# A change to a kernel

A Trainium2 kernel in Tile for eight cores. Each change is traced through the code before it is run; then its result is given, and at the end why.

## The inputs

From the reference program:

~~~python
kernel_name = 'mk_sandwich_d1_jaxref_r4_087db0'
_drawn_inputs = setup_float32
def setup_float32(seed: int=0):
    np.random.seed(seed)
    _w = jnp.asarray
    def _L0_attn_setup():
        import jax, jax.numpy as jnp
        import numpy as np
        N_EMBED = 512
        N_HEAD = 16
        HEAD_DIM = N_EMBED // N_HEAD
        def _rotate(x):
            x1, x2 = jnp.split(x, 2, axis=-1)
            return jnp.concatenate((-x2, x1), axis=-1)
        key = jax.random.key(0)
        k1, k2, k3 = jax.random.split(key, 3)
        B, T = (2, 512)
        x = jax.random.normal(k1, (B, T, N_EMBED), dtype=jnp.float32)
        w_attn = jax.random.normal(k2, ((N_HEAD + 2) * HEAD_DIM, N_EMBED), dtype=jnp.float32) * 0.02
        w_out = jax.random.normal(k3, (N_EMBED, N_EMBED), dtype=jnp.float32) * 0.02
        return {'x': x, 'w_attn': w_attn, 'w_out': w_out}
    _L0_attn_in = _L0_attn_setup()
    def _L0_ffn_setup():
        import jax, jax.numpy as jnp
        import numpy as np
        key = jax.random.key(0)
        k1, k2, k3, k4 = jax.random.split(key, 4)
        B, S, D_IN, D_OUT = (4, 1024, 512, 512)
        x = jax.random.normal(k1, (B, S, D_IN), dtype=jnp.float32)
        weight = jax.random.normal(k2, (D_OUT, D_IN), dtype=jnp.float32) * 0.02
        scale_weight = jax.random.uniform(k3, (D_OUT,), dtype=jnp.float32, minval=0.5, maxval=1.5)
        bias = jax.random.normal(k4, (D_OUT,), dtype=jnp.float32) * 0.02
        return {'x': x, 'weight': weight, 'scale_weight': scale_weight, 'bias': bias}
    _L0_ffn_in = _L0_ffn_setup()
    _d = {'L0_attn_x': _L0_attn_in['x'], 'L0_attn_w_attn': _L0_attn_in['w_attn'], 'L0_attn_w_out': _L0_attn_in['w_out'], 'L0_ffn_weight': _L0_ffn_in['weight'], 'L0_ffn_scale_weight': _L0_ffn_in['scale_weight'], 'L0_ffn_bias': _L0_ffn_in['bias']}
    _x0 = _d['L0_attn_x']
    _d['L0_attn_x'] = jax.random.normal(jax.random.fold_in(jax.random.key(0), 1), (1, 2048, 512), dtype=_x0.dtype)
    del _x0
    return _d
def setup_float32(seed=0):
    import zlib
    import numpy as np
    out = dict(_drawn_inputs(seed))
    spreads = {}
    factors = {}
    for name, (base, spread) in spreads.items():
        noise = np.random.default_rng([zlib.crc32(name.encode()), seed]).standard_normal(out[name].shape)
        drawn = base * np.exp(spread * noise) if base else spread * noise
        out[name] = jnp.asarray(drawn.astype(out[name].dtype))
    for name, factor in factors.items():
        out[name] = (out[name] * factor).astype(out[name].dtype)
    return out
def setup_inputs():
    return {k: jnp.asarray(v).astype(jnp.bfloat16) for k, v in setup_float32(0).items()}
~~~

## The kernel

This version passes the check below.

~~~python
import heapq
import numpy as np
import ml_dtypes
from concourse import mybir
import concourse.bass as bass
from concourse.libnrt import PhysicalAddress, get_dma_mask_from_physical, logical_to_physical_core_id
BF = mybir.dt.bfloat16
F32 = mybir.dt.float32
ACTF = mybir.ActivationFunctionType
ALU = mybir.AluOpType
ENG = mybir.EngineType
GROUPS = [list(range(8))]
PSUM = bass.MemoryType.PSUM
EPS = 1e-5
SCALE = 32.0 ** -0.5
CHUNKS = [(0, 0, 128), (1, 0, 64), (1, 64, 64)]
SLOW = [(0, 0, 128), (1, 0, 128)]
ALL = CHUNKS + SLOW
SAFE = 36.0
def input_shard_spec():
    return {"L0_attn_x": (None, ("core_a", "core_b", "hbm"), None)}
def _tables():
    d = 32
    pos = np.asarray(10000.0 ** ((-2.0 * np.arange(0, d, 2) - 1.0) / d), dtype=np.float32)
    ang = np.arange(2048, dtype=np.float32)[:, None] * pos[None, :]
    rot = np.concatenate((ang, ang), axis=-1)
    cos, sin = np.cos(rot), np.sin(rot)
    tab = np.stack([np.tile(cos.T, (4, 1)), np.tile(sin.T, (4, 1))])
    tab = tab.reshape(2, 128, 8, 2, 128).transpose(2, 1, 3, 0, 4).reshape(8, 128, 512)
    rm = np.zeros((128, 128), np.float32)
    for m in range(128):
        if m % 32 < 16:
            rm[m + 16, m] = -1.0
        else:
            rm[m - 16, m] = 1.0
    mats = np.concatenate([np.eye(128, dtype=np.float32), rm], axis=1)
    pair = []
    for nb in (2, 4):
        q = 128 // nb
        pair.append((np.arange(128)[:, None] % q == np.arange(128)[None, :] % q).astype(np.float32) / nb)
    bones = np.kron(np.eye(4, dtype=np.float32), np.ones((32, 32), np.float32))
    return (tab.astype(ml_dtypes.bfloat16), mats.astype(ml_dtypes.bfloat16), np.concatenate(pair, axis=1), bones.astype(ml_dtypes.bfloat16))
def kernel(tc, ins, outs):
    nc = tc.nc
    x = ins["L0_attn_x"]
    wa = ins["L0_attn_w_attn"]
    wo = ins["L0_attn_w_out"]
    wf = ins["L0_ffn_weight"]
    sw = ins["L0_ffn_scale_weight"]
    bi = ins["L0_ffn_bias"]
    out = outs[0]
    tab_np, mats_np, pair_np, bones_np = _tables()
    tab_d = nc.inline_tensor(tab_np, name="rope_tab")
    mats_d = nc.inline_tensor(mats_np, name="id_rot")
    bones_d = nc.inline_tensor(bones_np, name="bones")
    pair_d = nc.inline_tensor(pair_np, name="pairs")
    with (
        tc.tile_pool(name="sb", bufs=1) as sb,
        tc.tile_pool(name="wk", bufs=2) as wk,
        tc.tile_pool(name="ps", bufs=1, space=PSUM) as ps,
    ):
        every = sb.tile([128, 8, 320], BF, name="every")
        stats = sb.tile([128, 8, 2], F32, name="stats")
        rbs = [sb.tile([128, 8, 4 * qc], BF, name=f"rb{n}") for n, (_, _, qc) in enumerate(ALL)]
        with tc.collective(
            replica_groups=GROUPS,
            shared_outs=[every[:], stats[:]] + [rb[:] for rb in rbs],
            sems=2 + len(ALL),
        ) as cc:
            with tc.manual_schedule(engines={ENG.PE, ENG.Activation, ENG.DVE, ENG.Pool, ENG.SP}):
                _body(tc, nc, sb, wk, ps, cc, every, rbs, x, wa, wo, wf, sw, bi, out, tab_d, mats_d, pair_d, bones_d, stats)
def _body(tc, nc, sb, wk, ps, cc, every, rbs, x, wa, wo, wf, sw, bi, out, tab_d, mats_d, pair_d, bones_d, stats):
    xr = x[0]
    mats = sb.tile([128, 256], BF, name="mats")
    ident, rotm = mats[:, 0:128], mats[:, 128:256]
    xs = [sb.tile([128, 512], BF, name=f"xs{t}") for t in range(2)]
    wkv = sb.tile([64, 512], BF, name="wkv")
    wq = [sb.tile([128, 512], BF, name=f"wq{g}") for g in range(4)]
    tab = sb.tile([128, 2, 2, 128], BF, name="tab")
    pairm = sb.tile([128, 256], F32, name="pairm")
    won = sb.tile([128, 4, 512], BF, name="won")
    wfn = sb.tile([128, 4, 512], BF, name="wfn")
    swt = sb.tile([128, 4], BF, name="swt")
    ball = sb.tile([128, 512], BF, name="ball")
    ones = sb.tile([128, 32], BF, name="ones")
    nc.vector.memset(ones[:], 1.0)
    zero = sb.tile([128, 512], BF, name="zero")
    nc.vector.memset(zero[:], 0.0)
    epsc = sb.tile([128, 1], F32, name="epsc")
    nc.vector.memset(epsc[:], EPS)
    mhalf = sb.tile([128, 1], F32, name="mhalf")
    nc.vector.memset(mhalf[:], -0.5)
    mask = sb.tile([128, 2], F32, name="mask")
    for i in range(4):
        nc.vector.memset(mask[32 * i:32 * i + 32, 0:1], 1.0 - i % 2)
        nc.vector.memset(mask[32 * i:32 * i + 32, 1:2], float(i % 2))
    kz = [sb.tile([128, 16, 128], BF, name=f"kz{pr}") for pr in range(2)]
    vs = sb.tile([128, 16, 32], BF, name="vs")
    nc.sync.dma_start(out=xs[0][:], in_=xr[0:128, :])
    nc.scalar.dma_start(out=mats[:], in_=mats_d[:, :])
    nc.sync.dma_start(out=xs[1][:], in_=xr[128:256, :])
    nc.scalar.dma_start(out=wkv[:], in_=wa[512:576, :])
    nc.scalar.preload_act_table_set("natural_log_exp_and_others")
    for g in range(4):
        nc.sync.dma_start(out=wq[g][:], in_=wa[g * 128:(g + 1) * 128, :])
    pid = nc.gpsimd.partition_id()
    nc.gpsimd.dma_start(out=tab[:].rearrange("p a b c -> p (a b c)"), in_=tab_d[bass.ds(pid, 1)].rearrange("o p f -> (o p) f"))
    vpid = nc.vector.partition_id()
    nc.sync.dma_start(out=won[:], in_=wo.rearrange("(t p) i -> p t i", p=128))
    nc.sync.dma_start(out=wfn[:], in_=wf.rearrange("(t p) i -> p t i", p=128))
    nc.sync.dma_start(out=pairm[:], in_=pair_d[:, :])
    bones = sb.tile([128, 128], BF, name="bones")
    nc.sync.dma_start(out=bones[:], in_=bones_d[:, :])
    with nc.allow_non_contiguous_dma(reason="512 scale values, one per weight row"):
        nc.sync.dma_start(out=swt[:], in_=sw.rearrange("(t p) -> p t", p=128))
    nc.sync.dma_start(out=ball[:], in_=bi.rearrange("(o f) -> o f", o=1).to_broadcast([128, 512]))
    xes = {}
    for n, (t, qo, qc) in enumerate(CHUNKS):
        nb, W = 128 // qc, 4 * qc
        if nb == 1:
            xes[n] = xs[t]
            continue
        xe = sb.tile([128, W], BF, name=f"xe{n}")
        for cb in range(nb):
            nc.sync.dma_start(out=xe[cb * qc:(cb + 1) * qc, :], in_=xr[t * 128 + qo:t * 128 + qo + qc, cb * W:(cb + 1) * W])
        xes[n] = xe
    def misc(shape, dt, name):
        return ps.tile(shape, dt, name=name, tag="misc", bufs=2)
    def rsqrt_of(v, name):
        r = wk.tile([128, 1], F32, name=name)
        nc.gpsimd.tensor_tensor(r[:], v, mhalf[:], ALU.pow)
        return r
    def act_rsqrt(v, name):
        lg = wk.tile([128, 1], F32, name="lg")
        nc.scalar.activation(lg[:], v, ACTF.Ln, bias=epsc[:, 0:1])
        r = wk.tile([128, 1], F32, name=name)
        nc.scalar.activation(r[:], lg[:], ACTF.Exp, scale=-0.5)
        return r
    wqT = sb.tile([128, 4, 4, 128], BF, name="wqT")
    wkT = sb.tile([128, 4, 4, 32], BF, name="wkT")
    wvT = sb.tile([128, 4, 32], BF, name="wvT")
    xnT = sb.tile([128, 4, 256], BF, name="xnT")
    QT = sb.tile([128, 2, 4, 128], BF, name="QT")
    mine = sb.tile([128, 320], BF, name="mine")
    def ln_tile(t):
        st = wk.tile([128, 6], F32, name="st")
        nc.vector.bn_stats(st[:], xs[t][:])
        mv = sb.tile([128, 2], F32, name=f"xmv{t}")
        nc.vector.bn_aggr(mv[:], st[:])
        rs = act_rsqrt(mv[:, 1:2], "rs")
        return mv, rs
    def xn_tile(t, mv, rs):
        xn = wk.tile([128, 512], BF, name="xn")
        nc.vector.tensor_scalar(xn[:], xs[t][:], mv[:, 0:1], rs[:, 0:1], ALU.subtract, ALU.mult)
        return xn
    def spin(m, w=None):
        w = misc([128, 512], F32, "spin") if w is None else w
        for _ in range(m):
            nc.tensor.matmul(w[:], zero[:, 0:128], zero[:], start=True, stop=True)
    def xT_tile(t, xn):
        px = misc([128, 4, 128], BF, "px")
        for c in range(4):
            nc.tensor.transpose(px[:, c, :], xn[:, c * 128:(c + 1) * 128], ident)
        nc.vector.tensor_copy(xnT[:, :, t * 128:(t + 1) * 128], px[:])
    def xt(t, c):
        return xnT[:, c, t * 128:(t + 1) * 128]
    def wq_T(g, pw, eng):
        for c in range(4):
            nc.tensor.transpose(pw[:, c, :], wq[g][:, c * 128:(c + 1) * 128], ident)
        if eng:
            nc.vector.tensor_copy(wqT[:, g], pw)
        else:
            nc.scalar.copy(wqT[:, g], pw)
    def k_mm(t, kv):
        for c in range(4):
            nc.tensor.matmul(kv[:, 0:128], wkT[:, c].rearrange("p r d -> p (r d)"), xt(t, c), start=c == 0, stop=c == 3)
    def v_mm(t, kv):
        for c in range(4):
            nc.tensor.matmul(kv[:, 256:288], xt(t, c), wvT[:, c], start=c == 0, stop=c == 3)
    def k_copy(kv):
        ka = wk.tile([128, 128], BF, name="ka")
        nc.scalar.copy(ka[:], kv[:, 0:128])
        return ka
    def k_rot(t, kv, ka):
        nc.tensor.matmul(kv[:, 128:256], rotm, ka[:], start=True, stop=True)
        nc.scalar.copy(mine[:, 256 + t * 32:288 + t * 32], kv[:, 256:288])
        cos, sin = tab[:, t, 0, :], tab[:, t, 1, :]
        k1 = wk.tile([128, 128], BF, name="k1")
        k2 = wk.tile([128, 128], BF, name="k2")
        nc.vector.tensor_tensor(k1[:], ka[:], cos, ALU.mult)
        nc.vector.tensor_tensor(k2[:], kv[:, 128:256], sin, ALU.mult)
        nc.vector.tensor_tensor(mine[:, t * 128:(t + 1) * 128], k1[:], k2[:], ALU.add)
    def q_mm(t, qp, gs):
        for g in gs:
            for c in range(4):
                nc.tensor.matmul(qp[:, g * 128:(g + 1) * 128], wqT[:, g, c, :], xt(t, c), start=c == 0, stop=c == 3)
    def q_copy(qp, gs, on_act):
        n = len(gs)
        qa = wk.tile([128, n, 128], BF, name="qa")
        src = qp[:, gs[0] * 128:(gs[-1] + 1) * 128].rearrange("p (g q) -> p g q", g=n)
        if on_act:
            nc.scalar.copy(qa[:], src)
        else:
            nc.vector.tensor_copy(qa[:], src)
        return qa
    def q_rot(t, qr, qa, gs):
        n = len(gs)
        qr = qr[:, gs[0] * 128:(gs[-1] + 1) * 128]
        nc.tensor.matmul(qr, rotm, qa[:].rearrange("p g q -> p (g q)"), start=True, stop=True)
        q1 = wk.tile([128, n, 128], BF, name="q1")
        q2 = wk.tile([128, n, 128], BF, name="q2")
        cb = tab[:, t, 0, :].unsqueeze(1).to_broadcast([128, n, 128])
        sbc = tab[:, t, 1, :].unsqueeze(1).to_broadcast([128, n, 128])
        nc.vector.tensor_tensor(q1[:], qa[:], cb, ALU.mult)
        nc.vector.tensor_tensor(q2[:], qr.rearrange("p (g q) -> p g q", g=n), sbc, ALU.mult)
        nc.vector.tensor_tensor(QT[:, t, gs[0]:gs[-1] + 1, :], q1[:], q2[:], ALU.add)
    def kT(kb, pr, ii):
        return kz[pr][64 * ii:64 * ii + 64, kb, :]
    def vv(kb):
        return vs[:, kb, :]
    def spread(j, src):
        kk = src[:, 0:256].rearrange("p (b k) -> p b k", b=2)
        for pr in range(2):
            nc.vector.tensor_scalar(kz[pr][:, 2 * j:2 * j + 2, :], kk, mask[:, pr:pr + 1], None, ALU.mult)
        nc.vector.tensor_copy(vs[:, 2 * j:2 * j + 2, :], src[:, 256:320].rearrange("p (b d) -> p b d", b=2))
    bankA = ps.tile([128, 512], F32, name="bankA", tag="bankA", bufs=1)
    bankB = ps.tile([128, 512], F32, name="bankB", tag="bankB", bufs=1)
    spin(7)
    l0 = ln_tile(0)
    pk = misc([128, 4, 64], BF, "pk")
    for c in range(4):
        nc.tensor.transpose(pk[:, c, :], wkv[:, c * 128:(c + 1) * 128], ident[0:64, 0:64])
    nc.scalar.copy(wkT[:], pk[:, :, 0:32].unsqueeze(2).to_broadcast([128, 4, 4, 32]))
    nc.scalar.copy(wvT[:], pk[:, :, 32:64])
    l1 = ln_tile(1)
    xn0 = xn_tile(0, *l0)
    pw0 = ps.tile([128, 2, 4, 256], BF, name="pw0", tag="sc", bufs=2)
    wq_T(0, pw0[:, 0, :, 0:128], 0)
    pw1 = ps.tile([128, 2, 4, 256], BF, name="pw1", tag="sc", bufs=2)
    wq_T(1, pw1[:, 0, :, 0:128], 0)
    xT_tile(0, xn0)
    spin(1, bankB)
    xn1 = xn_tile(1, *l1)
    k_mm(0, bankA)
    v_mm(0, bankA)
    ka0 = k_copy(bankA)
    spin(1, bankB)
    xT_tile(1, xn1)
    k_rot(0, bankA, ka0)
    spin(1, bankB)
    k_mm(1, bankB)
    v_mm(1, bankB)
    ka1 = k_copy(bankB)
    pw2 = misc([128, 4, 128], BF, "pw")
    wq_T(2, pw2[:], 1)
    qpA = ps.tile([128, 2, 512], F32, name="qpA", tag="sc", bufs=2)
    q_mm(0, qpA[:, 0], (0, 1))
    k_rot(1, bankB, ka1)
    inc = cc.remote_dma_broadcast_einops(every[:], mine[:], remote_sem=cc.sems[0], repeat="R p f -> S p R f")
    cc.wait_inc(cc.sems[0], inc, acquire=[every[:]])
    pw3 = misc([128, 4, 128], BF, "pw")
    wq_T(3, pw3[:], 1)
    qa0 = q_copy(qpA[:, 0], (0, 1), True)
    qpB = ps.tile([128, 2, 512], F32, name="qpB", tag="sc", bufs=2)
    q_mm(0, qpB[:, 0], (2, 3))
    q_rot(0, qpA[:, 1], qa0, (0, 1))
    qb0 = q_copy(qpB[:, 0], (2, 3), True)
    q_mm(1, bankA, (0, 1))
    q_rot(0, qpB[:, 1], qb0, (2, 3))
    spread(0, mine)
    q_mm(1, bankA, (2, 3))
    spin(2, bankB)
    qa1 = q_copy(bankA, (0, 1, 2, 3), True)
    def q_tile1():
        qr = misc([128, 512], F32, "qr1")
        q_rot(1, qr, qa1, (0, 1, 2, 3))
        yield 1
    def spread_rest():
        for j in range(1, 8):
            spread(j, every[:, bass.ds((vpid + j) & 7, 1), :].rearrange("p o f -> p (o f)"))
            if j > 1:
                yield 3
    woT = sb.tile([128, 4, 512], BF, name="woT")
    wfT = sb.tile([128, 4, 512], BF, name="wfT")
    bc = sb.tile([128, 512], F32, name="bc")
    preps = {}
    def prep_bias():
        st = wk.tile([128, 6], F32, name="wst")
        nc.vector.bn_stats(st[:], ball[:])
        mv = wk.tile([128, 2], F32, name="wmv")
        nc.vector.bn_aggr(mv[:], st[:])
        nc.vector.tensor_scalar(bc[:], ball[:], mv[:, 0:1], None, ALU.subtract)
        yield 1
    def prep_weights():
        for src, dst in ((won, woT), (wfn, wfT)):
            if src is wfn:
                for t in range(4):
                    nc.gpsimd.tensor_scalar(wfn[:, t], wfn[:, t], swt[:, t:t + 1], None, ALU.mult)
            for c in range(4):
                pw = misc([128, 4, 128], BF, "pw2")
                for t in range(4):
                    nc.tensor.transpose(pw[:, t, :], src[:, t, c * 128:(c + 1) * 128], ident)
                flat = pw[:].rearrange("p t o -> p (t o)")
                st = wk.tile([128, 6], F32, name="wst")
                nc.vector.bn_stats(st[:], flat)
                mv = wk.tile([128, 2], F32, name="wmv")
                nc.vector.bn_aggr(mv[:], st[:])
                nc.vector.tensor_scalar(dst[:, c], flat, mv[:, 0:1], None, ALU.subtract)
                yield 3
    def pair(nb):
        return pairm[:, (nb // 2 - 1) * 128:(nb // 2) * 128]
    def prep_group(n):
        t, qo, qc = ALL[n]
        nb, W = 128 // qc, 4 * qc
        xc0 = sb.tile([128, W], F32, name=f"xc0_{n}")
        if nb == 1:
            mean = l0[0] if t == 0 else l1[0]
            nc.vector.tensor_scalar(xc0[:], xs[t][:], mean[:, 0:1], None, ALU.subtract)
            preps[n] = xc0, mean, bc
            return
        mean = sb.tile([128, 1], F32, name=f"mean{n}")
        bl = sb.tile([128, W], F32, name=f"bl{n}")
        for cb in range(nb):
            p = slice(cb * qc, (cb + 1) * qc)
            nc.gpsimd.tensor_copy(bl[p, :], bc[p, cb * W:(cb + 1) * W])
        st = wk.tile([128, 6], F32, name="wst")
        nc.vector.bn_stats(st[:], xes[n][:])
        mv = wk.tile([128, 2], F32, name="wmv")
        nc.vector.bn_aggr(mv[:], st[:])
        yield 2
        pm = misc([128, 1], F32, "pm")
        nc.tensor.matmul(pm[:], pair(nb), mv[:, 0:1], start=True, stop=True)
        nc.vector.tensor_copy(mean[:], pm[:])
        nc.vector.tensor_scalar(xc0[:], xes[n][:], mean[:, 0:1], None, ALU.subtract)
        preps[n] = xc0, mean, bl
    def inv_rms(v, qc, name, psum=False, tail=False):
        nb, W = 128 // qc, 4 * qc
        acc = wk.tile([128, 1], F32, name="ssq")
        if psum and not tail:
            st = wk.tile([128, 6], F32, name="est")
            nc.vector.bn_stats(st[:], v)
            mv = wk.tile([128, 2], F32, name="emv")
            nc.vector.bn_aggr(mv[:], st[:])
            nc.vector.tensor_scalar(acc[:], mv[:, 0:1], mv[:, 0:1], mv[:, 1:2], ALU.mult, ALU.add)
        elif psum:
            jk = wk.tile([128, W], F32, name="jk")
            nc.scalar.activation(jk[:], v, ACTF.Square, scale=float(W) ** -0.5, accum_out=acc[:])
        else:
            jk = wk.tile([128, W], F32, name="jk")
            nc.vector.scalar_tensor_tensor(jk[:], v, 1.0 / W, v, ALU.mult, ALU.mult, accum_out=acc[:])
        return acc, name
    def finish_rms(h, nb, tail=False):
        acc, name = h
        src = acc
        if nb > 1:
            src = misc([128, 1], F32, "pm")
            nc.tensor.matmul(src[:], pair(nb), acc[:], start=True, stop=True)
        if tail:
            return act_rsqrt(src[:], name)
        ve = wk.tile([128, 1], F32, name="eve")
        nc.vector.tensor_scalar_add(ve[:], src[:], EPS)
        return rsqrt_of(ve[:], name)
    ats = {}
    def banks(c):
        N = 4 * CHUNKS[c][2]
        if N == 512:
            return bankA[:, 0:N], bankB[:, 0:N]
        b = bankA if c % 2 else bankB
        return b[:, 0:N], b[:, N:2 * N]
    def clear(c):
        N = 4 * CHUNKS[c][2]
        b = bankA if c % 2 else bankB
        for i in range(4):
            nc.tensor.matmul(b[32 * i:32 * i + 32, 0:2 * N], zero[:, 0:32], zero[:, 0:2 * N], start=True, stop=False, tile_position=(0, 32 * i))
    def normalize(c):
        qc = CHUNKS[c][2]
        N = 4 * qc
        ats[c] = sb.tile([128, 4, qc], BF, name=f"at{c}")
        pv, sm = banks(c)
        if N == 512:
            pe = sb.tile([128, N], F32, name="pe")
            se = sb.tile([128, N], F32, name="se")
            nc.vector.tensor_copy(pe[:], pv)
            nc.vector.tensor_copy(se[:], sm)
            pv, sm = pe[:], se[:]
        rc = wk.tile([128, N], F32, name="rc")
        if c == len(CHUNKS) - 1:
            lg = wk.tile([128, N], F32, name="lgs")
            nc.scalar.activation(lg[:], sm, ACTF.Ln)
            nc.scalar.activation(rc[:], lg[:], ACTF.Exp, scale=-1.0)
        else:
            nc.vector.reciprocal(rc[:], sm)
        nc.vector.tensor_tensor(ats[c][:].rearrange("p g q -> p (g q)"), pv, rc[:], ALU.mult)
    def epilogue(n):
        t, qo, qc = ALL[n]
        nb, W = 128 // qc, 4 * qc
        at = ats[n]
        tail = n == len(CHUNKS) - 1
        xc0, mean, bl = preps[n]
        def room(shape, dt, name):
            if tail:
                return ps.tile(shape, dt, name=name, tag="sc", bufs=2)
            return misc(shape, dt, name)
        y = room([128, W], F32, "y")
        for g in range(4):
            for cb in range(nb):
                p = slice(cb * qc, (cb + 1) * qc)
                nc.tensor.matmul(y[p, :], at[:, g, :], woT[:, g, cb * W:(cb + 1) * W], start=g == 0, stop=g == 3)
            if not tail and g < 3 and (nb == 1 or g == 1):
                yield 1
        h = inv_rms(y[:], qc, "r1", psum=True, tail=tail)
        yield 2
        r1 = finish_rms(h, nb, tail)
        xc = wk.tile([128, W], BF, name="xc")
        nc.vector.scalar_tensor_tensor(xc[:], y[:], r1[:, 0:1], xc0[:], ALU.mult, ALU.add)
        h = inv_rms(xc[:], qc, "r2")
        yield 3
        J = W // 128
        pt = room([128, J, 128], BF, "pxt")
        for j in range(J):
            nc.tensor.transpose(pt[:, j, :], xc[:, j * 128:(j + 1) * 128], ident)
        xcT = wk.tile([128, J, 128], BF, name="xcT")
        nc.vector.tensor_copy(xcT[:], pt[:])
        yield 1
        r2 = finish_rms(h, nb, tail)
        x1 = wk.tile([128, W], F32, name="x1")
        nc.vector.tensor_scalar(x1[:], xc[:], mean[:, 0:1], None, ALU.add)
        z = room([128, W], F32, "z")
        for c in range(4):
            ci, j = divmod(c, J)
            for cb in range(nb):
                p = slice(cb * qc, (cb + 1) * qc)
                nc.tensor.matmul(z[p, :], xcT[:, j, ci * qc:(ci + 1) * qc], wfT[:, c, cb * W:(cb + 1) * W], start=c == 0, stop=c == 3)
            if not tail and c < 3 and (nb == 1 or c == 1):
                yield 1
        zt = wk.tile([128, W], F32, name="zt")
        nc.vector.scalar_tensor_tensor(zt[:], z[:], r2[:, 0:1], bl[:], ALU.mult, ALU.add)
        h = inv_rms(zt[:], qc, "r3")
        yield 3
        r3 = finish_rms(h, nb, tail)
        ot = sb.tile([128, W], BF, name=f"ot{n}")
        nc.vector.scalar_tensor_tensor(ot[:], zt[:], r3[:, 0:1], x1[:], ALU.mult, ALU.add)
        send(n, ot)
    def send(n, ot):
        t, qo, qc = ALL[n]
        nb, W = 128 // qc, 4 * qc
        rb = rbs[n]
        sem = cc.sems[2 + n]
        orow = out[0].rearrange("(r q) d -> q r d", r=8)
        q0 = t * 128 + qo
        if n >= len(CHUNKS):
            inc = cc.remote_dma_broadcast_einops(rb[:], ot[:], remote_sem=sem, repeat="R p f -> S p R f")
            cc.wait_inc(sem, inc, acquire=[rb[:]])
            nc.gpsimd.dma_start(out=orow[q0:q0 + qc], in_=rb[:])
            return
        for arm in tc.SwitchCoreId([ENG.Pool, ENG.SP], n=128):
            r = arm.logical % 8
            root = logical_to_physical_core_id(arm.logical - r, arm.node_id_4)
            if r:
                pa = PhysicalAddress.from_phys(root, node_id=arm.node_id_4)
                cc.remote_dma(
                    rb[:, r, :], ot[:], remote_sem=sem, pid=pa.pnc, routing_id=pa.rid,
                    dma_engine_mask=get_dma_mask_from_physical(arm.pa.phys, root),
                )
            else:
                cc.wait_entry_barrier(synchronizes=[rb[:]])
                tot = 0
                for rr in range(1, 8):
                    src = logical_to_physical_core_id(arm.logical + rr, arm.node_id_4)
                    tot += bin(get_dma_mask_from_physical(src, root)).count("1")
                ov = orow[q0:q0 + qc].rearrange("q r (cb f) -> cb q r f", cb=nb)
                for cb in range(nb):
                    nc.sync.dma_start(out=ov[cb, :, 0, :], in_=ot[cb * qc:(cb + 1) * qc, :])
                cc.wait_inc(sem, tot, acquire=[rb[:]])
                for cb in range(nb):
                    nc.sync.dma_start(out=ov[cb, :, 1:8, :], in_=rb[cb * qc:(cb + 1) * qc, 1:8, :])
    flag = sb.tile([1, 1], mybir.dt.int32, name="flag")
    AX = mybir.AxisListType.X
    def bound():
        st = sb.tile([128, 2], F32, name="st_mine")
        m2 = sb.tile([128, 2], F32, name="st_q")
        identf = sb.tile([128, 128], F32, name="identf")
        nc.gpsimd.tensor_copy(identf[:], ident)
        jobs = (
            (mine[:, 0:256], st[:, 1:2], 256),
            (QT[:, 0].rearrange("p g q -> p (g q)"), m2[:, 0:1], 512),
            (QT[:, 1].rearrange("p g q -> p (g q)"), m2[:, 1:2], 512),
        )
        for src, dst, n in jobs:
            sq = wk.tile([128, 512], BF, name="sq")
            nc.gpsimd.tensor_tensor(sq[:, 0:n], src, src, ALU.mult)
            yield 5
            pn = misc([128, 512], F32, "pn")
            nc.tensor.matmul(pn[:, 0:n], bones[:], sq[:, 0:n], start=True, stop=True)
            nc.vector.reduce_max(dst, pn[:, 0:n], AX)
        nc.vector.tensor_tensor(st[:, 0:1], m2[:, 0:1], m2[:, 1:2], ALU.max)
        inc = cc.remote_dma_broadcast_einops(stats[:], st[:], remote_sem=cc.sems[1], repeat="R p f -> S p R f")
        cc.wait_inc(cc.sems[1], inc, acquire=[stats[:]])
        yield 20
        mx = sb.tile([128, 2], F32, name="st_max")
        nc.vector.reduce_max(mx[:], stats[:].rearrange("p r c -> p c r"), AX)
        pr = sb.tile([128, 1], F32, name="st_prod")
        nc.vector.tensor_tensor(pr[:], mx[:, 0:1], mx[:, 1:2], ALU.mult)
        yield 2
        pb = misc([1, 128], F32, "pb")
        nc.tensor.matmul(pb[:], pr[:], identf[:], start=True, stop=True)
        worst = sb.tile([1, 1], F32, name="worst")
        nc.vector.reduce_max(worst[:], pb[:], AX)
        nc.vector.tensor_scalar(flag[:], worst[:], (SAFE / SCALE) ** 2, None, ALU.is_le)
    def slow_head(t, g, i, at):
        p = slice(32 * i, 32 * i + 32)
        ss = [ps.tile([128, 2, 512], F32, name="ss", tag="sc", bufs=2) for _ in range(2)]
        mx = wk.tile([128, 3], F32, name="smx")
        P = wk.tile([128, 2, 1024], BF, name="sP")
        sums = wk.tile([128, 4], F32, name="ssum")
        for h in range(2):
            for j in range(2):
                kb = 8 * h + 4 * j
                nc.tensor.matmul(
                    ss[h][:, j, :], QT[p, t, g, :], kz[i % 2][p, kb:kb + 4, :].rearrange("p b k -> p (b k)"),
                    start=True, stop=True, tile_position=(32 * i, 0),
                )
            nc.vector.reduce_max(mx[:, h:h + 1], ss[h][:].rearrange("p j k -> p (j k)"), AX)
        nc.vector.tensor_scalar(mx[:, 2:3], mx[:, 0:1], mx[:, 1:2], -SCALE, ALU.max, ALU.mult)
        for h in range(2):
            nc.scalar.activation(
                P[:, h, :], ss[h][:].rearrange("p j k -> p (j k)"), ACTF.Exp, bias=mx[:, 2:3], scale=SCALE,
                accum_out=sums[:, h:h + 1],
            )
        nc.vector.tensor_tensor(sums[:, 2:3], sums[:, 0:1], sums[:, 1:2], ALU.add)
        nc.vector.reciprocal(sums[:, 3:4], sums[:, 2:3])
        nc.vector.tensor_scalar(P[:], P[:], sums[:, 3:4], None, ALU.mult)
        pT = wk.tile([128, 16, 128], BF, name="sPT")
        for b in range(4):
            tr = misc([128, 4, 128], BF, "str")
            for c in range(4):
                kb = 4 * b + c
                nc.tensor.transpose(tr[:, c, :], P[:, kb // 8, (kb % 8) * 128:(kb % 8 + 1) * 128], ident)
            nc.vector.tensor_copy(pT[:, 4 * b:4 * b + 4, :], tr[:])
        o = misc([128, 128], F32, "so")
        for kb in range(16):
            nc.tensor.matmul(o[p, :], vs[:, kb, :], pT[:, kb, :], start=kb == 0, stop=kb == 15, tile_position=(0, 32 * i))
        nc.vector.tensor_copy(at[p, g, :], o[p, :])
    def slow_path():
        for t in range(2):
            n = len(CHUNKS) + t
            ats[n] = sb.tile([128, 4, 128], BF, name=f"at{n}")
            for g in range(4):
                for i in range(4):
                    slow_head(t, g, i, ats[n])
            for _ in prep_group(n):
                pass
            for _ in epilogue(n):
                pass
    stream = []
    for n, (t, qo, qc) in enumerate(CHUNKS):
        nk = 128 // qc
        for kg in range(16 // nk):
            for pr in range(2):
                stream.append((n, kg, pr, kg == 16 // nk - 1 and pr == 1))
    def scores(k):
        n, kg, pr, _ = stream[k]
        t, qo, qc = CHUNKS[n]
        N, nk = 4 * qc, 128 // qc
        s = ps.tile([128, 2, 512], F32, name="s", tag="sc", bufs=2)
        for kk in range(nk):
            for ii in range(2):
                nc.tensor.matmul(
                    s[:, ii, kk * N:(kk + 1) * N],
                    kT(kg * nk + kk, pr, ii),
                    QT[64 * ii:64 * ii + 64, t, :, qo:qo + qc],
                    start=True, stop=True,
                )
        return s
    U = len(stream)
    def gather(n, k, pt, which):
        _, kg, pr, _ = stream[k]
        qc = CHUNKS[n][2]
        N, nk = 4 * qc, 128 // qc
        for kk in range(nk):
            for ii in range(2):
                i = pr + 2 * ii
                kb = kg * nk + kk
                acc = banks(n)[which]
                yield (acc[32 * i:32 * i + 32], ones[:] if which else vv(kb), pt[:, ii, kk * N:(kk + 1) * N], i, kb == 0 and n == 0, kb == 15 and (n == 0 or which == (0 if k == U - 1 else 1)))
    def accumulate(*lists):
        lists = [list(v) for v in lists]
        for j in range(max(len(v) for v in lists)):
            for v in lists:
                for dst, w, p, i, first, end in v[j // 2 * 2:j // 2 * 2 + 2] if j % 2 == 0 else ():
                    nc.tensor.matmul(dst, w, p, start=first, stop=end, tile_position=(0, 32 * i))
    def finish(c, k):
        normalize(c)
        start_bg(k + {512: 7, 256: 3, 128: 2}[4 * CHUNKS[c][2]], epilogue(c))
    heap = []
    seq = [0]
    def run_bg(k):
        while heap and heap[0][0] <= k:
            due, _, g = heapq.heappop(heap)
            d = next(g, None)
            if d is not None:
                seq[0] += 1
                heapq.heappush(heap, (max(due, k) + d, seq[0], g))
    def start_bg(k, g):
        seq[0] += 1
        heapq.heappush(heap, (k, seq[0], g))
    sr = spread_rest()
    next(sr)
    start_bg(0, sr)
    start_bg(1, q_tile1())
    start_bg(5, bound())
    start_bg(6, prep_weights())
    start_bg(8, prep_bias())
    start_bg(20, prep_group(0))
    start_bg(24, prep_group(1))
    start_bg(40, prep_group(2))
    U = len(stream)
    held = None
    sq = {0: scores(0), 1: scores(1)}
    for k in range(U):
        n, kg, pr, last = stream[k]
        s = sq.pop(k)
        pt = wk.tile([128, 2, 512], BF, name="pt", bufs=4)
        nc.scalar.activation(pt[:], s[:], ACTF.Exp, scale=SCALE)
        if k + 2 < U:
            sq[k + 2] = scores(k + 2)
        if held and held[0] != n:
            accumulate(gather(*held, 1))
            finish(held[0], k)
            held = None
        if kg == 0 and pr == 0 and n:
            clear(n)
        if k == U - 1:
            accumulate(gather(*held, 1), gather(n, k, pt, 1))
            accumulate(gather(n, k, pt, 0))
        else:
            accumulate(gather(n, k, pt, 0), gather(*held, 1) if held else ())
        held = (n, k, pt)
        run_bg(k)
    finish(held[0], U)
    engines = [ENG.PE, ENG.Activation, ENG.DVE, ENG.Pool]
    ok = nc.values_load(flag[0:1, 0:1], engines=engines, min_val=0, max_val=1)
    while heap:
        run_bg(heap[0][0])
    with tc.If(ok == 0, preferred_fallthrough_block=False):
        slow_path()
~~~

## The check

Each version is built for the chip and then run in the instruction-level simulator with its race detector on. The run must end, and the outputs must be finite and agree with the reference within bounds. A version can fail by a data race, a semaphore race, a deadlock, NaN or inf, wrong values, a read of memory that it has not written, or a refusal by the build. The simulator fills memory that was never written with NaN and refuses most reads of bytes that still belong to an earlier tile. Tile gives a tile its slot at its first write; tiles of one tag take their slots in the order in which the code first writes them, while other ready work may be reordered; a deadlock over slots is found when the kernel is built.

## Change 1, to the kernel above

~~~diff
--- before.py
+++ after.py
@@ -61,15 +61,16 @@
     ):
         every = sb.tile([128, 8, 320], BF, name="every")
         stats = sb.tile([128, 8, 2], F32, name="stats")
+        fold = sb.tile([128, 8, 256], BF, name="fold")
         rbs = [sb.tile([128, 8, 4 * qc], BF, name=f"rb{n}") for n, (_, _, qc) in enumerate(ALL)]
         with tc.collective(
             replica_groups=GROUPS,
-            shared_outs=[every[:], stats[:]] + [rb[:] for rb in rbs],
-            sems=2 + len(ALL),
+            shared_outs=[every[:], stats[:], fold[:]] + [rb[:] for rb in rbs],
+            sems=3 + len(ALL),
         ) as cc:
             with tc.manual_schedule(engines={ENG.PE, ENG.Activation, ENG.DVE, ENG.Pool, ENG.SP}):
-                _body(tc, nc, sb, wk, ps, cc, every, rbs, x, wa, wo, wf, sw, bi, out, tab_d, mats_d, pair_d, bones_d, stats)
-def _body(tc, nc, sb, wk, ps, cc, every, rbs, x, wa, wo, wf, sw, bi, out, tab_d, mats_d, pair_d, bones_d, stats):
+                _body(tc, nc, sb, wk, ps, cc, every, rbs, x, wa, wo, wf, sw, bi, out, tab_d, mats_d, pair_d, bones_d, stats, fold)
+def _body(tc, nc, sb, wk, ps, cc, every, rbs, x, wa, wo, wf, sw, bi, out, tab_d, mats_d, pair_d, bones_d, stats, fold):
     xr = x[0]
     mats = sb.tile([128, 256], BF, name="mats")
     ident, rotm = mats[:, 0:128], mats[:, 128:256]
@@ -391,6 +392,121 @@
         else:
             nc.vector.reciprocal(rc[:], sm)
         nc.vector.tensor_tensor(ats[c][:].rearrange("p g q -> p (g q)"), pv, rc[:], ALU.mult)
+    onesd = sb.tile([128, 128], BF, name="onesd")
+    tailc = {}
+    def prep_fold():
+        nc.gpsimd.memset(onesd[:], 1.0 / 512)
+        wfm = sb.tile([128, 4, 64], BF, name="wfm")
+        nc.vector.tensor_copy(wfm[:], wfT[:, :, bass.ds(vpid * 64, 64)])
+        yield 1
+        cs = misc([128, 64], F32, "cs")
+        for c in range(4):
+            nc.tensor.matmul(cs[:], onesd[:], wfm[:, c, :], start=c == 0, stop=c == 3)
+        wfc = sb.tile([128, 4, 64], BF, name="wfc")
+        nc.vector.tensor_tensor(wfc[:], wfm[:], cs[:].unsqueeze(1).to_broadcast([128, 4, 64]), ALU.subtract)
+        yield 2
+        mp = misc([128, 4, 64], F32, "mp")
+        for ic in range(4):
+            for mt in range(4):
+                nc.tensor.matmul(mp[:, ic, :], won[:, mt, ic * 128:(ic + 1) * 128], wfc[:, mt, :], start=mt == 0, stop=mt == 3)
+            if ic < 3:
+                yield 1
+        mc = sb.tile([128, 256], BF, name="mc")
+        nc.vector.tensor_copy(mc[:], mp[:].rearrange("p i o -> p (i o)"))
+        sem = cc.sems[2 + len(ALL)]
+        inc = cc.remote_dma_broadcast_einops(fold[:], mc[:], remote_sem=sem, repeat="R p f -> S p R f")
+        cc.wait_inc(sem, inc, acquire=[fold[:]])
+    def prep_tail(n):
+        t, qo, qc = CHUNKS[n]
+        nb, W = 128 // qc, 4 * qc
+        rs = l1[1]
+        std = sb.tile([128, 1], F32, name="std")
+        for cb in range(nb):
+            nc.vector.reciprocal(std[cb * qc:(cb + 1) * qc, :], rs[qo:qo + qc, :])
+        xp = misc([128, W], F32, "xp")
+        for c in range(4):
+            for cb in range(nb):
+                p = slice(cb * qc, (cb + 1) * qc)
+                nc.tensor.matmul(
+                    xp[p, :], xnT[:, c, t * 128 + qo:t * 128 + qo + qc], wfT[:, c, cb * W:(cb + 1) * W],
+                    start=c == 0, stop=c == 3,
+                )
+        xw = sb.tile([128, W], F32, name="xw")
+        nc.vector.tensor_scalar(xw[:], xp[:], std[:, 0:1], None, ALU.mult)
+        yield 1
+        xc0, _, bl = preps[n]
+        s4 = sb.tile([128, 4], F32, name="s4")
+        for j, (a, f, c) in enumerate(((xc0, 1.0, xc0), (xw, 1.0, xw), (xw, 2.0, bl), (bl, 1.0, bl))):
+            jk = wk.tile([128, W], F32, name="jk")
+            nc.vector.scalar_tensor_tensor(jk[:], a[:], f / W, c[:], ALU.mult, ALU.mult, accum_out=s4[:, j:j + 1])
+            yield 1
+        pm = misc([128, 4], F32, "pm")
+        nc.tensor.matmul(pm[:], pair(nb), s4[:], start=True, stop=True)
+        c4 = sb.tile([128, 4], F32, name="c4")
+        nc.vector.tensor_copy(c4[:], pm[:])
+        tailc[n] = xw, c4
+    def last_epilogue(n):
+        t, qo, qc = CHUNKS[n]
+        nb, W = 128 // qc, 4 * qc
+        at = ats[n]
+        xc0, _, bl = preps[n]
+        xw, c4 = tailc[n]
+        y = ps.tile([128, W], F32, name="y", tag="sc", bufs=2)
+        gg = ps.tile([128, W], F32, name="gg", tag="sc", bufs=2)
+        for g in range(4):
+            for cb in range(nb):
+                p = slice(cb * qc, (cb + 1) * qc)
+                nc.tensor.matmul(y[p, :], at[:, g, :], woT[:, g, cb * W:(cb + 1) * W], start=g == 0, stop=g == 3)
+        for g in range(4):
+            for cb in range(nb):
+                p = slice(cb * qc, (cb + 1) * qc)
+                w = fold[:, 4 * cb:4 * cb + 4, g * 64:(g + 1) * 64]
+                nc.tensor.matmul(gg[p, :], at[:, g, :], w, start=g == 0, stop=g == 3)
+        sy = wk.tile([128, 2], F32, name="sy")
+        sg = wk.tile([128, 3], F32, name="sg")
+        def dot(a, f, c, dst):
+            jk = wk.tile([128, W], F32, name="jk")
+            nc.vector.scalar_tensor_tensor(jk[:], a, f / W, c, ALU.mult, ALU.mult, accum_out=dst)
+        def square(a, dst):
+            jk = wk.tile([128, W], F32, name="jka")
+            nc.scalar.activation(jk[:], a, ACTF.Square, scale=float(W) ** -0.5, accum_out=dst)
+        def horner(name, a, r, b):
+            o = wk.tile([128, 1], F32, name=name)
+            nc.vector.tensor_scalar(o[:], a, r[:, 0:1], b, ALU.mult, ALU.add)
+            return o
+        square(y[:], sy[:, 0:1])
+        dot(y[:], 2.0, xc0[:], sy[:, 1:2])
+        p1 = misc([128, 2], F32, "pm")
+        nc.tensor.matmul(p1[:], pair(nb), sy[:], start=True, stop=True)
+        square(gg[:], sg[:, 0:1])
+        dot(gg[:], 2.0, xw[:], sg[:, 1:2])
+        r1 = act_rsqrt(p1[:, 0:1], "r1")
+        c1 = wk.tile([128, 2], F32, name="c1")
+        nc.vector.tensor_copy(c1[:], p1[:])
+        dot(gg[:], 2.0, bl[:], sg[:, 2:3])
+        p2 = misc([128, 3], F32, "pm")
+        nc.tensor.matmul(p2[:], pair(nb), sg[:], start=True, stop=True)
+        h1 = horner("h1", c1[:, 0:1], r1, c1[:, 1:2])
+        h2 = horner("h2", h1[:], r1, c4[:, 0:1])
+        r2 = act_rsqrt(h2[:], "r2")
+        z0 = wk.tile([128, W], F32, name="z0")
+        nc.vector.scalar_tensor_tensor(z0[:], gg[:], r1[:, 0:1], xw[:], ALU.mult, ALU.add)
+        c2 = wk.tile([128, 3], F32, name="c2")
+        nc.vector.tensor_copy(c2[:], p2[:])
+        h3 = horner("h3", c2[:, 0:1], r1, c2[:, 1:2])
+        h4 = horner("h4", h3[:], r1, c4[:, 1:2])
+        h5 = horner("h5", c2[:, 2:3], r1, c4[:, 2:3])
+        h6 = horner("h6", h4[:], r2, h5[:])
+        h7 = horner("h7", h6[:], r2, c4[:, 3:4])
+        r3 = act_rsqrt(h7[:], "r3")
+        zt = wk.tile([128, W], F32, name="zt")
+        nc.vector.scalar_tensor_tensor(zt[:], z0[:], r2[:, 0:1], bl[:], ALU.mult, ALU.add)
+        x1 = wk.tile([128, W], F32, name="x1")
+        nc.vector.scalar_tensor_tensor(x1[:], y[:], r1[:, 0:1], xes[n][:], ALU.mult, ALU.add)
+        ot = sb.tile([128, W], BF, name=f"ot{n}")
+        nc.vector.scalar_tensor_tensor(ot[:], zt[:], r3[:, 0:1], x1[:], ALU.mult, ALU.add)
+        send(n, ot)
+        yield 1
     def epilogue(n):
         t, qo, qc = ALL[n]
         nb, W = 128 // qc, 4 * qc
@@ -591,7 +707,7 @@
                     nc.tensor.matmul(dst, w, p, start=first, stop=end, tile_position=(0, 32 * i))
     def finish(c, k):
         normalize(c)
-        start_bg(k + {512: 7, 256: 3, 128: 2}[4 * CHUNKS[c][2]], epilogue(c))
+        start_bg(k + {512: 7, 256: 3, 128: 2}[4 * CHUNKS[c][2]], last_epilogue(c) if c == len(CHUNKS) - 1 else epilogue(c))
     heap = []
     seq = [0]
     def run_bg(k):
@@ -613,7 +729,9 @@
     start_bg(8, prep_bias())
     start_bg(20, prep_group(0))
     start_bg(24, prep_group(1))
-    start_bg(40, prep_group(2))
+    start_bg(30, prep_fold())
+    start_bg(36, prep_group(2))
+    start_bg(41, prep_tail(2))
     U = len(stream)
     held = None
     sq = {0: scores(0), 1: scores(1)}
~~~

### Trace

1. Hunks in order.
 - `fold` [128,8,256] BF is added (4096 B per partition), listed in `shared_outs`, with `sems=3 + len(ALL)` = 8, and passed to `_body`.
 - `prep_fold` is new. It uses `onesd`, `wfm`, `wfc`, `mc`, misc PSUM tiles `cs` and `mp`, and `cc.sems[7]`.
 - `prep_tail` is new. It uses `std`, `xw`, `s4`, `c4`, and misc tiles `xp` and `pm`.
 - `last_epilogue` is new. It uses `y` and `gg` in tag "sc", two misc tiles, and small `wk` tiles.
 - `finish` selects `last_epilogue` for c == 2.
 - The schedule gains `prep_fold` at 30 and `prep_tail(2)` at 41, and `prep_group(2)` moves from 40 to 36.

2. Semaphore index. `send` uses `cc.sems[2 + n]` for n = 0..4, so 2..6, and 0 and 1 belong to `every` and `stats`. The new `cc.sems[2 + len(ALL)]` is 7, the last of 8. No other wait or increment uses it. One broadcast is issued per core and one `wait_inc` follows. Every core sends before it waits, so no cycle across cores arises here.

3. Are `wfT` and `won` complete when `prep_fold` reads them? `prep_weights` starts at 6 and yields 3 eight times. Trips fall at 6, 9, 12, 15 (woT) and 18, 21, 24, 27 (wfT). `wfm` is copied at 30, so all four `dst[:, c]` writes precede it in the code. `won` is never scaled in place; only `wfn` is.

4. The dynamic slice `wfT[:, :, bass.ds(vpid * 64, 64)]` is on the Vector engine with its own `vpid`. For ids 0..7 the starts are 0..448 and the end is 512, inside the tile. `tab_d[bass.ds(pid, 1)]` already indexes a dimension of 8 with an unmasked id. Does slot R of `fold` hold core R's columns? `spread_rest` skips slot `vpid` of `every` because `mine` covers it, which fixes the same id-to-slot map. Columns land at R*64.

5. Algebra of the fold. `cs` sums over four chunks with 1/512, exact in bf16, giving each column's mean over input channels m. `wfc` is wfT less that mean. `mp[:, ic, :]` contracts `won[:, mt, ic*128:...]` with `wfc[:, mt, :]`, both indexed m = mt*128 + p. Centring wo over m, as `woT` does, is equivalent to centring wfT over m, so the product equals woT·wfT. Rows are i = ic*128 + p, matching `at[:, g, :]`.
 For nb = 2, `fold[:, 4*cb:4*cb+4, g*64:(g+1)*64]` is 4×64 = 256 columns, starting at cb*256. The three-dimensional moving operand has the same form as `QT[64 * ii:64 * ii + 64, t, :, qo:qo + qc]`.

6. PSUM in `prep_fold`. `mp` is 1 KiB, one bank. Its four groups run one after another, each closed before the next start. The Trainium skill's PSUM page says a start clears bits, not data, over the bank, so finished columns survive. `mp` spans trips 33..36 in tag misc. `prep_group(1)` used its `pm` at 26, `bound` resumes at 40, and `prep_group(2)` at 36 takes no PSUM until 38. No third claimant exists.

7. Misc pressure around 39..46. `epilogue(0)` starts at 39 and holds `y` until `xc` at 44. `xp` is written and drained into `xw` inside trip 41. `pb` is written and reduced at 42. Could `pb` be bound to wait on `y`? Tile takes a slot from the free pool, and `xp`'s last reader, the `xw` instruction, is earlier in DVE order than anything needing `pb`. For its slot, PE's `pb` matmul waits only for that. The `pm` of `prep_tail` falls at 46; `epilogue(0)` takes `pt` at 47. No cycle.

8. `prep_tail(2)`: t=1, qo=64, qc=64, nb=2, W=256. `rs = l1[1]` comes from `wk` name "rs" with bufs 2. Was it overwritten? Only the two `ln_tile` calls make that name; later `act_rsqrt` calls use "r1", "r2", "r3". Both slots keep their data. The `lg` tile rotates, but is not kept.
 `std[0:64]` reads `rs[64:128]`: a Vector operation whose input and output start in different quadrants. The Vector page models this only as a hold on start, not a hang, since the hang needs two SBUF tensor inputs. Each AP is 64 partitions starting at 0 or 64. No refusal is visible.

9. `xp` values: `xnT` columns 192..255 are the normalised rows of this chunk, written once. Groups for cb = 0 and 1 are open together in partitions 0-63 and 64-127, distinct quadrants, so their starts do not clear each other. Multiplying by 1/rs gives xc0·wfT. `preps[2]` is set at 38, before the read at 42. `bl` is complete at 36, after `bc` at 8. `s4` is filled in columns 0..3 before the matmul at 46, and `c4` is complete long before 66.

10. `last_epilogue` order. `finish(2, 64)` queues it at 66, drained by `while heap`. It does all work, calls `send`, then yields 1; the next resume ends it. `y` and `gg` take the two "sc" slots after scores 62 and 63 are read by their exponentials. 4 KiB slots hold 1 KiB tiles. Total banks stay 2 + 4 + 2 = 8.

11. Formula check. With A = mean y², B = mean 2·y·xc0, C = `c4[0]`: h2 = (A·r1 + B)·r1 + C, the mean square of xc. h4 = c2[0]·r1² + c2[1]·r1 + `c4[1]` is the mean square of z0. h5 = c2[2]·r1 + `c4[2]`. h7 = h4·r2² + h5·r2 + `c4[3]`, the mean square of zt. `dot` carries the factor 2 and `s4` column 2 does too. `pair(2)` averages the two half rows. `act_rsqrt` adds EPS each time. `x1` uses raw x, equal to xc0 + mean. Extra rounding is bf16 in `wfc`, `fold` and `at`, of the same order as the replaced bf16 `xc`. The subtractive terms stay small against C near 1.

12. Operand legality. `dot` has one PSUM input (y or gg) and one SBUF input; `z0` and `x1` likewise; `c1` and `c2` move the PSUM coefficients to SBUF before `horner`, whose scalars are all F32. `wfc` has one PSUM input, broadcast. Pool's only new compute instruction touches `onesd`, in SBUF.
 Could the ACT `square(y[:])` collide with the DVE `dot` on one bank? Nothing here runs in a critical section, and Tile serialises same-bank pairs of engines. `p1` read by Ln and by the `c1` copy closes likewise.

13. Write before read for `fold`: `cc.wait_inc(sem, inc, acquire=[fold[:]])` is issued at 36, and `gg` reads at 66. `sy` has columns 0, 1 and `sg` columns 0..2 written before their matmuls. The slow path calls the unchanged `epilogue(3)` and `epilogue(4)`. Growth is about 12 KiB; the rest is far below the partition limit, so space is no concern.

14. Weighing. No certain fault appears. The riskiest new access is the remote-written `fold` read by PE; it is closed by the `wait_inc` with `acquire=[fold[:]]` on a semaphore of its own. Residual doubts are the builder's view of the partition-shifted reciprocal and of the `vpid * 64` slice. The forecast is that the version ends with matching values.

Verdict before the run: it passes the check (chance of passing: 82 in 100).

### Result

The version passed the check.

## Why change 1 passed

A near version deadlocked:

~~~text
concourse.bass_interp.DeadlockException: Deadlock detected!
Tile pb_1042 (needed by I-1043, InstMatmult from kernel.py::624) is waiting for a slot of tag 'misc' of pool 'ps' (bufs=2); all of that tag's slots are held by xp_1021, y_981.
If the tiles on a line above must be live at the same time, raise bufs= for their tag or give some of them another tag.
Core 0, ins I-1045, InstTensorReduce from kernel.py::626 deadlocked waiting for instruction I-1043, InstMatmult from kernel.py::624 to complete in instruction I-1045
Core 0, ins I-1046, InstTensorScalarPtr from kernel.py::627 deadlocked waiting for instruction I-1045, InstTensorReduce from kernel.py::626 to complete in instruction I-1046
[cut]
~~~

From that version to this one:

~~~diff
--- before.py
+++ after.py
@@ -432,6 +432,4 @@
                     start=c == 0, stop=c == 3,
                 )
-            if c == 1:
-                yield 1
         xw = sb.tile([128, W], F32, name="xw")
         nc.vector.tensor_scalar(xw[:], xp[:], std[:, 0:1], None, ALU.mult)
~~~

It could most easily have broken in tag "misc", where `bufs=2` leaves two slots for interleaved generators. `epilogue(0)` starts at trip 32 + 7 = 39. Its `y` spans trips 39 to 44, because it yields between the matmuls of its accumulation group and `xc` still reads `y` at 44. `bound` asks for `pb` at trip 42. `prep_tail(2)`, started at 41, takes the other slot for `xp`.

In this version, the eight `xp` matmuls and the reader `nc.vector.tensor_scalar(xw[:], xp[:], ...)` are all issued at trip 41, before the first `yield 1`. So `xp` has its last reader ahead of `pb`, and `pb` can take its slot.

The near version had `if c == 1: yield 1` inside the matmul loop. `xp` was then half built when trip 42 came. `bound` was queued for 42 at trip 40, while `prep_tail` and `epilogue(0)` were queued at 41, so `bound` ran first. The message shows the result: `pb_1042` waits while both slots are "held by xp_1021, y_981". The remaining `xp` matmuls stood behind the `pb` matmul on PE under `tc.manual_schedule`, so the slot could not come free. The slot rule is from the message; the trips are from the code.

The `fold` reads are ordered by `acquire=[fold[:]]`: later reads wait for the count.

On a chip. No chip run of this version is shown, and a pass in the simulator leaves that open.

The trace in hindsight. The forecast was right. Step 7 decided it: `xp` "is written and drained into `xw` inside trip 41", so `pb` at 42 finds a slot while `y` is open.

False: step 10, "queues it at 66". With 4 * 64 = 256, the offset is 3, so `finish(2, 64)` gives 67. Step 13 repeats it: "`gg` reads at 66"; the value is 67. Neither changes the order, since `mc` is sent at 36 and `c4` is written at 46. Step 11 is also wrong to count `at` as extra rounding: `ats[c]` was already a BF tile in the version before the change.

The pass settles, for the check, the doubts on the reciprocal across start partitions and on the `vpid * 64` slice. Step 4 rested the slice partly on the existing `tab_d` read.

To carry over. When a background generator is added over a two-slot PSUM tag under a manual schedule, list trip by trip which tiles are still unread at each yield, and check that another generator's request cannot come up while both slots are held by half-finished tiles.
